# A change to a kernel

A Trainium2 kernel in raw Bass. Each change is traced through the code before it is run; then its result is given, and at the end why.

## The inputs

From the reference program:

~~~python
kernel_name = 'mk_early_fusion_d1_tok_img4096_r4_9c5c8c'
~~~

The reference program's inputs, by name, type and shape:

~~~text
x: float32 [16, 128, 64, 2]
txt: float32 [16, 77, 1024]
L0_tok_log_dt: float32 [128]
L0_tok_B: float32 [128, 64, 2]
L0_tok_inv_A_real: float32 [128, 64]
L0_tok_A_imag: float32 [128, 64]
L0_attn_Wqkv: float32 [1024, 1088]
L0_attn_Wo: float32 [1024, 1024]
L0_ffn_base_W: float32 [1024, 1024]
L0_ffn_base_b: float32 [1024]
L0_ffn_router_W: float32 [15, 1024]
L0_ffn_router_b: float32 [15]
L0_ffn_A: float32 [8, 16, 1024]
L0_ffn_B: float32 [8, 1024, 16]
L0_ffn_expert_map: int32 [15]
~~~

## The kernel

This version passes the check below. Parts that the changes do not touch are left out, as marked.

~~~python
import math
from contextlib import ExitStack
import numpy as np
import concourse.bass as bass
from concourse import mybir
F32, F32R, I32 = mybir.dt.float32, mybir.dt.float32r, mybir.dt.int32
ALU, ACT, AX = mybir.AluOpType, mybir.ActivationFunctionType, mybir.AxisListType
SEQS, CH, STATES = 16, 128, 64
TXT, DM = 77, 1024
S = CH + TXT
TOK = SEQS * S
HEADS, HD = 32, 32
KC = DM // 128
EXPERTS, RANK, ROUTES = 8, 16, 15
ER = EXPERTS * RANK
EPS = 1e-5
AH = DM // 128
ROUND = 1.5 * 2.0 ** 23
TWO_PI = 6.28318
HCH = 16
MIX_STEPS = CH // HCH
QRING = 3
PAIRS = SEQS // 2
PT = 2 * S
SLOTS = 9
BANKS = 3
GH = 8
UNITS = 8
TEXT_ROWS = GH * TXT
PACKS = [(f, min(128, TEXT_ROWS - f)) for f in range(0, TEXT_ROWS, 128)]
PACK_STEP = [0, 2, 3, 5, 6]
MASK_COLS = CH + len(PACKS) * S
TILES = [(0, 0, CH), (0, CH, TXT), (1, 0, CH), (1, CH, TXT)]
FULL = TOK // 128
REST = TOK - FULL * 128
ARW = 144
EARLY = 3
TILES_OUT = FULL + 1
LATER = TILES_OUT - EARLY
RSQRT_GUESS = float(0x5F3759DF)
NEWTON = 3
def wait_count(eng, sem, count):
    if isinstance(count, int) and count <= 0:
        return
    eng.wait_ge(sem, count)
def wait_apart(eng, sem, count, met, met_count=1):
    if isinstance(count, int):
        wait_count(eng, sem, count)
        return
    value = eng.to_reg(count)
    eng.wait_ge(met, met_count)
    eng.wait_ge(sem, value)
class Chain:
    def __init__(self, eng, sem, base=0, met=None):
        self.eng, self.sem, self.base, self.n, self.met = eng, sem, base, 0, met
    def issued(self, ins):
        self.n += 1
        ins.then_inc(self.sem, 1)
    def wait(self, apart=False):
        if apart:
            wait_apart(self.eng, self.sem, self.base + self.n, self.met)
        else:
            self.eng.wait_ge(self.sem, self.base + self.n)
    def done(self, ins, apart=False):
        self.n += 1
        ins.then_inc(self.sem, 1)
        if apart:
            wait_apart(self.eng, self.sem, self.base + self.n, self.met)
        else:
            self.eng.wait_ge(self.sem, self.base + self.n)
RSQRT_LINKS = 1 + 3 * NEWTON
def rsqrt_step(nc, k, y, v, t):
    if k == 0:
        return nc.vector.tensor_scalar(y.bitcast(I32), v.bitcast(I32), -0.5, RSQRT_GUESS, ALU.mult, ALU.add)
    if k % 3 == 1:
        return nc.vector.tensor_tensor(t, y, y, ALU.mult)
    if k % 3 == 2:
        return nc.vector.scalar_tensor_tensor(out=t, in0=t, scalar=-0.5, in1=v, op0=ALU.mult, op1=ALU.mult)
    return nc.vector.scalar_tensor_tensor(out=y, in0=t, scalar=1.5, in1=y, op0=ALU.add, op1=ALU.mult)
def rsqrt_newton(nc, link, y, v, t):
    for k in range(RSQRT_LINKS):
        link(rsqrt_step(nc, k, y, v, t))
def exp_exact(nc, link, y, x, n, r):
    v = nc.vector
    link(v.tensor_scalar(n, x, 1.0 / math.log(2.0), ROUND, ALU.mult, ALU.add))
    link(v.tensor_scalar(n, n, ROUND, None, ALU.subtract))
    link(v.scalar_tensor_tensor(out=r, in0=n, scalar=-0.693359375, in1=x, op0=ALU.mult, op1=ALU.add))
    link(v.scalar_tensor_tensor(out=r, in0=n, scalar=0.693359375 - math.log(2.0), in1=r, op0=ALU.mult, op1=ALU.add))
    link(v.tensor_scalar(y, r, 1.0 / 5040, None, ALU.mult))
    for k in (6, 5, 4, 3, 2, 1):
        link(v.scalar_tensor_tensor(out=y, in0=y, scalar=1.0 / math.factorial(k), in1=r, op0=ALU.add, op1=ALU.mult))
    link(v.tensor_scalar(n.bitcast(I32), n, 2.0 ** 23, 127 * 2.0 ** 23, ALU.mult, ALU.add))
    link(v.scalar_tensor_tensor(out=y, in0=y, scalar=1.0, in1=n, op0=ALU.add, op1=ALU.mult))
def mixer_block(nc, ctx, io, W):
    def sb(name, shape, dt=F32):
        return ctx.enter_context(nc.sbuf_tensor(name, shape, dt))
    def sem(name):
        return ctx.enter_context(nc.semaphore(name))
# ... lines 99 to 107 left out
    Q = sb("Q", [128, QRING, HCH, 128])
    X, X2 = sb("X", [128, 2, HCH, AH, SEQS]), sb("X2", [128, 2, HCH, AH, SEQS])
    Y = sb("Y", [128, 2, HCH, 128])
    def tab_half(i, j):
        return tab[:, i].rearrange("p h a -> p (h a)").rearrange("p (k j c) -> p j k c", j=2, c=HCH * AH)[:, j]
    def tab_bank(k):
        return ps[k][:]
    def mag_b(step, half):
        if step == MIX_STEPS - 1:
            home = (xre, xim)[half][:, 0:CH // 2, :].rearrange("p h c -> p (h c)")
        else:
            home = W["ht"][:, 2 * half + step % 2, :]
        return home.rearrange("p (h b) -> p h b", h=HCH // 2)
    BANKS_STEP = HCH // 4
    HALF = HCH // 2
    ps = [ctx.enter_context(nc.psum_tensor(f"mix_ps{i}", [128, 4, 128], F32)) for i in range(BANKS_STEP)]
    arg = [ctx.enter_context(nc.psum_tensor(f"mix_arg{i}", [128, HALF, 128], F32)) for i in range(2)]
# ... lines 125 to 138 left out
    LDT_IAR, BRE, BIM, AIM = par[:, 0:2], par[:, 2], par[:, 3], par[:, 4]
    DT, ARE, RE, TURNS, DRE, DIM_ = (small[:, i] for i in range(6))
# ... lines 141 to 144 left out
    ROWS = 64
    splits = [X[:, 1].rearrange("p h a c -> p (h a c)")[:, i * MIX_STEPS * ROWS:(i + 1) * MIX_STEPS * ROWS]
              .rearrange("p (s r) -> p s r", r=ROWS) for i in range(2)]
    PIECES = KC + 1
    h_rows = io["h_dram"].rearrange("(c s) (a b) -> a c s b", s=S, b=128)
    def piece(dst, k):
        return dst[:, k * DM:(k + 1) * DM]
    STORED_STEP = 16 * AH
    X_LOADS = 4
    PHASES, COARSE = 3, 2 * HCH * AH
    LAST = MIX_STEPS - 1
    FINE = LAST - 1
    SP_LAST = 5
# ... lines 158 to 162 left out
    with nc.Block() as block:
# ... lines 164 to 200 left out
        def _(act):
            def half_of(x, half):
                return x[:, HALF * half:HALF * half + HALF, :]
            def round_turns(step, half):
                act.wait_ge(turns_done, 2 * step + half + 1)
                if step >= QRING:
                    act.wait_ge(mix_done, (step - QRING + 1) * BANKS_STEP)
                nc.scalar.activation(half_of(Q[:, step % QRING], half), arg[half][:], ACT.Identity, bias=phase[:, 3:4]).then_inc(rounded, 1)
            def wave(step):
                q = Q[:, step % QRING]
                act.wait_ge(frac_ready, 2 * step + 2)
                nc.scalar.activation(q, q, ACT.Sin, scale=-TWO_PI).then_inc(wave_ready, 1)
            def magnitudes(step):
                for half in range(2):
                    act.wait_ge(re_done, 2 * step + half + 1)
                    if step == LAST:
                        act.wait_ge(x_ready, MIX_STEPS // 2)
                        act.wait_ge(x2_ready, MIX_STEPS // 2)
                    elif step >= 2:
                        act.wait_ge(q_ready, 2 * (step - 2) + half + 1)
                    nc.scalar.activation(mag_b(step, half), arg[half][:], ACT.Exp).then_inc(mag_ready, 1)
            act.wait_ge(table_loaded, 48)
            nc.scalar.activation(steps_a[:].rearrange("p i c -> p (i c)"), W["ht"][:, 0, 0:COARSE], ACT.Copy).then_inc(table_ready, 1)
            for i in range(2):
                nc.scalar.activation(steps_r[i], steps_raw[i], ACT.Copy).then_inc(table_ready, 1)
            act.wait_ge(re_ready, 1)
            nc.scalar.activation(TH, RE, ACT.Tanh, scale=0.5).then_inc(tanh_ready, 1)
            for i in range(2):
                act.wait_ge(split_turned, i + 1)
                nc.scalar.activation(args_w[:, i], ps[i][:], ACT.Copy).then_inc(args_ready, 1)
            act.wait_ge(tab_args, 1)
            for j in range(2):
# ... lines 233 to 250 left out
            def hi_piece(k):
                act.wait_ge(w_loaded[k // 3], 16)
                nc.scalar.activation(piece(W["wq_hi"], k), piece(W["wq_lo"], k).bitcast(F32), ACT.Copy).then_inc(w_hi, 1)
            def copy_out(step, q):
                if q == 0 and step == 1:
                    act.wait_ge(tab_ready, 2)
                elif q == 0 and step >= 2:
                    act.wait_ge(y_stored[step % 2], STORED_STEP * (step // 2))
                act.wait_ge(mix_done, step * BANKS_STEP + q + 1)
                nc.scalar.activation(Y[:, step % 2, 4 * q:4 * q + 4, :], ps[q][:], ACT.Copy).then_inc(y_copied, 1)
            def split_at(step, q):
                if step in (2, 4):
                    return [step // 2 - 1] if q == 3 else []
                if step == FINE:
                    return [1 + q] if q else []
                return [FINE - 1 + q] if step == LAST else []
# ... lines 267 to 308 left out
            def lo_piece(k):
                dve.wait_ge(w_hi, k + 1)
                v.tensor_tensor(piece(W["wq_lo"], k), piece(W["wq_lo"], k).bitcast(F32), piece(W["wq_hi"], k).bitcast(F32), ALU.subtract).then_inc(w_lo, 1)
            def fraction(step):
                for half in range(2):
                    hs = slice(HALF * half, HALF * half + HALF)
                    dve.wait_ge(rounded, 2 * step + half + 1)
                    q = Q[:, step % QRING, hs]
                    v.scalar_tensor_tensor(out=q, in0=q, scalar=ROUND, in1=arg[half][:], op0=ALU.subtract, op1=ALU.subtract).then_inc(frac_ready, 1)
# ... lines 318 to 331 left out
            def waves(step):
                dve.wait_ge(wave_ready, step + 1)
                for half in range(2):
                    hs = slice(HALF * half, HALF * half + HALF)
                    dve.wait_ge(mag_ready, 2 * step + half + 1)
                    v.tensor_tensor(Q[:, step % QRING, hs], Q[:, step % QRING, hs], mag_b(step, half), ALU.mult).then_inc(q_ready, 1)
# ... lines 338 to 415 left out
            def powers(step, half, kind, done):
                rows = slice(step % 2 * ROWS, step % 2 * ROWS + ROWS)
                for i in range(2):
                    last = nc.tensor.matmul(arg[half][:, 4 * i:4 * i + 4, :], args_w[rows, kind, step // 2, :],
                                            steps_r[half][rows, i * 512:(i + 1) * 512], start=True, stop=True)
                last.then_inc(done, 1)
            def turns(step, half):
                if step >= 1:
                    pe.wait_ge(mag_ready, 2 * (step - 1) + half + 1)
                powers(step, half, 0, turns_done)
            def decay(step, half):
                pe.wait_ge(frac_ready, 2 * step + half + 1)
                powers(step, half, 1, re_done)
            def mix(step, q):
                pe.wait_ge(q_ready, 2 * step + q // 2 + 1)
                if step >= 1:
                    pe.wait_ge(y_copied, BANKS_STEP * (step - 1) + q + 1)
                for j in range(4 * q, 4 * q + 4):
                    for x, first in ((X, True), (X2, False)):
                        last = nc.tensor.matmul(ps[q][:, j % 4, :], x[:, step % 2, j].rearrange("p a c -> p (a c)"),
                                                Q[:, step % QRING, j, :], start=first, stop=not first)
                last.then_inc(mix_done, 1)
# ... lines 438 to 443 left out
            def coarse(kind, i, bank):
                for step in range(MIX_STEPS):
                    rows = slice(step % 2 * ROWS, step % 2 * ROWS + ROWS)
                    last = nc.tensor.matmul(ps[bank + step % 2][:, step // 2, :], args_w[rows, kind, step // 2, :], steps_a[rows, i, :],
                                            start=True, stop=True)
                last.then_inc(tab_args, 1)
# ... lines 450 to 478 left out
def attention_block(nc, ctx, io, W):
    def sb(name, shape, dt=F32):
        return ctx.enter_context(nc.sbuf_tensor(name, shape, dt))
    def pb(name, shape):
        return ctx.enter_context(nc.psum_tensor(name, shape, F32))
    def sem(name):
        return ctx.enter_context(nc.semaphore(name))
# ... lines 486 to 493 left out
    QR = 3 * HD + 4
    Qs = sb("Qs", [128, 2, GH, PT], F32R)
    Ks = sb("Ks", [128, 2, 2, S + 1], F32R)
    vT = sb("vT", [128, PT])
    V0, V1 = sb("V0", [128, 2, HD]), sb("V1", [128, 2, HD])
    Qt = sb("Qt", [128, 2, TEXT_ROWS], F32R)
    mask = sb("mask", [128, MASK_COLS])
    P, Pt = sb("P", [128, 2, GH, CH]), sb("Pt", [128, 2, len(PACKS), S])
    HALF_PACKS = [[k for k, at in enumerate(PACK_STEP) if at // 4 == half] for half in range(2)]
    nmax, den, rden = (sb(n, [128, 2, 2, 4 + max(len(k) for k in HALF_PACKS)]) for n in ("nmax", "den", "rden"))
    PTI, PTT = sb("PTI", [128, 2, GH, CH]), sb("PTT", [128, 2, 2, TEXT_ROWS])
    crow = PTI[:, 1].rearrange("p h t -> p (h t)")[:, 0:16 + 4 * (S + 1)]
    att = sb("att", [128, 2, 2, S])
    sc = [pb(f"sc{i}", [128, 512]) for i in range(2)]
    pt = [pb(f"pt{i}", [128, 512]) for i in range(2)]
    av = pb("av", [128, 512])
    pr = [pb(f"pr{i}", [128, 512]) for i in range(BANKS)]
    const_loaded, const_ready = sem("att_const_loaded"), sem("att_const_ready")
    h_loaded = W["h_loaded"]
    chain = sem("att_dve_chain")
    xn_ready = sem("xn_ready")
    main_done, main_hi, main_read = sem("main_done"), sem("main_hi"), sem("main_read")
    ln_turned, ln_hi, ln_read = sem("ln_turned"), sem("ln_hi"), sem("ln_read")
    vt_turned, vt_read = sem("vt_turned"), sem("vt_read")
    q_stacked = [sem("q_stacked0"), sem("q_stacked1")]
    text_packed = sem("text_packed")
    scores_done, scores_biased, exp_done = sem("scores_done"), sem("scores_biased"), sem("exp_done")
    recip_done, probs_ready = sem("recip_done"), sem("probs_ready")
    transposed, pT_copied = sem("transposed"), sem("pT_copied")
    av_done, att_copied = sem("av_done"), sem("att_copied")
    att_stored = [sem("att_stored0"), sem("att_stored1")]
    wo_loaded = [sem(f"wo_loaded{i}") for i in range(KC + 1)]
    rows_ready = sem("rows_ready")
    ta_loaded, res_loaded = [sem(f"ta_loaded{i}") for i in range(EARLY)], [sem(f"res_loaded{i}") for i in range(EARLY)]
    ta_hi, ta_lo, half_done, half_read, res_stored = sem("ta_hi"), sem("ta_lo"), sem("half_done"), sem("half_read"), sem("res_stored")
    wo_hi, wo_lo = sem("wo_hi"), sem("wo_lo")
    SCALE = HD ** -0.5
    STACKS = 3
    MAIN = [("q", 0), ("q", 1), ("q", 2), "kv", ("q", 3), ("q", 4), ("q", 5), ("q", 6), ("q", 7)]
    Q_SLOT = [MAIN.index(("q", k)) for k in range(KC)]
    KV_SLOT = MAIN.index("kv")
    MAIN_BANK = [0, 1, 0, 1, 0, 1, 0, 1, 2]
    VT_BANK = 2
    V_SLOT = 6
    LN_SLOT = SLOTS - 1
    LN_AT, LN_BANK, FIRST_BANK = [0, 1, 3, 4, 6, 8, 10, 12], [0, 1, 0, 1, 1, 1, 1, 1], [i % BANKS for i in range(KC)]
    def ln_chunk(slot, i, after):
        at = (slot - LN_SLOT) % SLOTS * GH + i - after
        return LN_AT.index(at) if at in LN_AT else None
    def ln_pair(p, slot, first, last):
        if slot == LN_SLOT:
            return p + 1 if last is False else None
        return p if not first and last is not None else None
    def banks_of(p):
        return FIRST_BANK if isinstance(p, int) and p == 0 else LN_BANK
    def last_in(banks, bank):
        return max(i for i in range(KC) if banks[i] == bank)
    SCORE_SLOT = [5, 6, 7, 8, 9, 10, 11, 12]
    def att_unit(slot, lag):
        for back in range(2):
            if slot + back * SLOTS - lag in SCORE_SLOT:
                return back, SCORE_SLOT.index(slot + back * SLOTS - lag)
        return None
    WO_PIECES = len(MAIN)
    WO_RING = 4
    SPLIT_AT = [GH * (n + 1) + 4 + 3 * h for n in range(WO_PIECES - 1) for h in range(2)] + [GH * SLOTS + 4, GH * SLOTS + 7]
    LO_AFTER = 2
    def wo_piece(last, slot, i, after=0):
        turn = GH * slot + i - after + (GH * SLOTS if last is None else 0)
        return SPLIT_AT.index(turn) if last in (True, None) and turn in SPLIT_AT else None
    OUT_FROM, HALVES = 4, 2 * EARLY
    A_HI_AT, A_LO_AT = [0, 12, 28], [2, 14, 30]
    RES_SLOT = [1, 2, 3]
    PACK_TEXT_AT = 5
    aT = [[w[:, :, r * 128:(r + 1) * 128] for w in xT] for r in range(2)]
    def out_half(slot, i, after=0):
        at = GH * slot + i - OUT_FROM - after
        return (at // KC, at % KC) if 0 <= at < HALVES * KC else (None, None)
    def part_of(w, n):
        if MAIN[n] == "kv":
            return w[:, KC * DM:(KC + 1) * DM].rearrange("p (k m) -> p k m", k=KC)
        j = MAIN[n][1]
        return w[:, 0:KC * DM].rearrange("p (k m) -> p k m", k=KC)[:, :, 128 * j:128 * j + 128]
    def wo_stage(n):
        return ht[:, n % WO_RING, :].rearrange("p (k m) -> p k m", k=KC)
    def half_of(x, half):
        return x[:, half * KC // 2:(half + 1) * KC // 2, :]
    def visit(body):
        def run():
            for p in range(PAIRS):
                body(p, p == 0, p == PAIRS - 1)
            body(PAIRS, False, None)
        return run
    def slots(p, first, last):
        for slot in range(SLOTS):
            def unit(lag, slot=slot):
                found = att_unit(slot, lag)
                if found is None:
                    return None
                back, j = found
                if (back and first) or (not back and last is None):
                    return None
                return (p - back, j)
            yield slot, (MAIN[slot] if last is not None else None), unit(0), unit(1), unit(2)
    def next_unit(p, slot, first, last):
        found = att_unit(slot, -1)
        if found is None or (found[0] and first) or (not found[0] and last is None):
            return None
        return p - found[0], found[1]
    def pack_of(i):
        return PACK_STEP.index(i) if i in PACK_STEP else None
    def columns(j, i):
        half, k = i // 4, pack_of(i)
        return (j % 2, half, slice(i % 4, i % 4 + 1)), None if k is None else (j % 2, half, slice(4 + k - HALF_PACKS[half][0], 5 + k - HALF_PACKS[half][0]))
    with nc.Block() as block:
        @block.sync
        def _(sp):
            def load_h(p, s):
                c, t0, n = TILES[s]
                r0 = p * PT + (c * S + t0)
                sp.dma_start(ht[0:n, s, :], io["h_dram"][bass.ds(r0, n), :]).then_inc(h_loaded[s], 16)
            def stack_q(p, k):
                g, r = k // 2, k % 2
                wait_apart(sp, main_read, SLOTS * p + Q_SLOT[k] + 1, const_loaded, 32)
                wait_count(sp, scores_done, 64 * p + 16 * g - 16)
                for row, src in ((0, q_hi), (HD, q_hi), (2 * HD, q_lo)):
                    sp.dma_start(Qs[row:row + HD, g % 2, 4 * r:4 * r + 4, :].bitcast(F32),
                                 src[:, r, :].bitcast(F32)).then_inc(q_stacked[r], 16)
            def store_att(p, j):
                g, b = j // 2, j % 2
                sp.wait_ge(att_copied, 8 * p + j + 1)
                dst = io["att_dram"].rearrange("(k p) t -> p k t", p=128)[:, 2 * g:2 * g + 2, bass.ds(p * PT + b * S, S)]
                sp.dma_start(dst, att[:, b, :, :]).then_inc(att_stored[b], 16)
            def load_wo(n):
                if n >= WO_RING:
                    sp.wait_ge(wo_lo, 2 * (n - WO_RING + 1))
                if MAIN[n] == "kv":
                    src = io["BT"].rearrange("p (k m) -> p k m", k=KC)
                else:
                    j = MAIN[n][1]
                    src = io["Wo"][j]
                sp.dma_start(wo_stage(n), src).then_inc(wo_loaded[n], 16)
            def load_at(t, par, done):
                sp.dma_start(W["at"][:, par], io["att_dram"].rearrange("(k p) t -> p k t", p=128)[:, :, t * 128:(t + 1) * 128]).then_inc(done, 16)
            def load_res(t):
                sp.dma_start(ht[:, RES_SLOT[t], :], io["h_dram"][t * 128:(t + 1) * 128, :]).then_inc(res_loaded[t], 16)
            def store_res(t):
                sp.wait_ge(half_read, 2 * t + 2)
                sp.dma_start(io["h_dram"][t * 128:(t + 1) * 128, :], ht[:, RES_SLOT[t], :]).then_inc(res_stored, 16)
            def body(p, first, last):
                for slot, main, sj, tj, aj in slots(p, first, last):
                    if slot == 1 and last is False:
                        sp.wait_ge(ln_turned, KC * p + KC)
# ... lines 647 to 678 left out
                    if slot == 0 and not first:
                        stack_q(p - 1, 7)
                    if aj is not None:
                        store_att(*aj)
            sp.dma_start(mask[:], io["mask"]).then_inc(const_loaded, 16)
            sp.dma_start(crow[96:100, :], io["rows"]).then_inc(const_loaded, 16)
# ... lines 685 to 692 left out
        def _(pe):
            def scores(p, j, i):
                g, b = j // 2, j % 2
                if i == 0:
                    for q in q_stacked:
                        pe.wait_ge(q, 16 * STACKS * (4 * p + g + 1))
                    pe.wait_ge(text_packed, 8 * p + j + 1)
                    if j == 0:
                        pe.wait_ge(main_read, SLOTS * p + KV_SLOT + 1)
                    if isinstance(p, int) and p + j == 0:
                        pe.wait_ge(rows_ready, 3)
                n = 64 * p + 8 * j + i
                wait_count(pe, scores_biased, n - 1)
                bank, q = sc[i % 2], Qs[0:QR, g % 2, i, b * S:(b + 1) * S]
                lasts = nc.tensor.matmul(bank[:, 0:CH], q[:, 0:CH], Ks[0:QR, g // 2, b, 0:CH], start=True, stop=True)
                k = pack_of(i)
                if k is not None:
                    f, n = PACKS[k]
                    lasts = nc.tensor.matmul(bank[0:n, CH:CH + S + 1], Qt[0:QR, b, f:f + n], Ks[0:QR, g // 2, b, :], start=True, stop=True)
                lasts.then_inc(scores_done, 1)
            def turn(p, j, i):
                if i % 4 == 0:
                    pe.wait_ge(probs_ready, 16 * p + 2 * j + i // 4 + 1)
                wait_count(pe, pT_copied, 64 * p + 8 * j + i - 1)
                bank = pt[i % 2]
                lastt = nc.tensor.transpose(bank[:, 0:CH], P[:, j % 2, i, :], ident[:])
                k = pack_of(i)
                if k is not None:
                    n, src = PACKS[k][1], Pt[:, j % 2, k, :]
                    nc.tensor.transpose(bank[:, CH:CH + n], src[0:n, 0:CH], ident[0:n, 0:n])
                    lastt = nc.tensor.transpose(bank[0:TXT, 2 * CH:2 * CH + n], src[0:n, CH:S], ident[0:n, 0:n])
                lastt.then_inc(transposed, 1)
            def values(p, j):
                b, o = j % 2, av
                pe.wait_ge(pT_copied, 64 * p + 8 * (j + 1))
                wait_count(pe, att_copied, 8 * p + j)
                if j == 0:
                    pe.wait_ge(vt_read, p + 1)
                for q in range(4):
                    out = o[32 * q:32 * q + 32, 0:2 * S].rearrange("p (c t) -> p c t", c=2)
                    nc.tensor.matmul(out[:, :, 0:CH], V0[:, b, :], PTI[:, j % 2, q:q + 5:4, :], start=True, stop=True)
                for q in range(4):
                    out = o[32 * q:32 * q + 32, 0:2 * S].rearrange("p (c t) -> p c t", c=2)
                    nc.tensor.matmul(out[:, :, CH:S], V0[:, b, :], PTT[:, j % 2, 0].rearrange("p (h t) -> p h t", t=TXT)[:, q:q + 5:4, :],
                                     start=True, stop=False)
                for q in range(4):
                    out = o[32 * q:32 * q + 32, 0:2 * S].rearrange("p (c t) -> p c t", c=2)
                    last = nc.tensor.matmul(out[:, :, CH:S], V1[0:TXT, b, :], PTT[0:TXT, j % 2, 1].rearrange("p (h t) -> p h t", t=TXT)[:, q:q + 5:4, :],
                                            start=False, stop=True)
                last.then_inc(av_done, 1)
            def three(out, w, cols, i):
                for m, (a, x) in enumerate(((0, 0), (0, 1), (1, 0))):
                    last = nc.tensor.matmul(out, w[a][:, i, cols], xT[x][:, i, :], start=(i == 0 and m == 0),
                                            stop=(i == KC - 1 and m == 2))
                return last
            def turn_ln(p, i):
                banks = banks_of(p)
                if i == 0:
                    pe.wait_ge(xn_ready, 4 * p + 4)
                if banks[i] in banks[:i]:
                    pe.wait_ge(ln_read, KC * p + max(k for k in range(i) if banks[k] == banks[i]) + 1)
                else:
                    wait_count(pe, main_read, SLOTS * p - 2 + banks[i])
                for s, (c, t0, n) in enumerate(TILES):
                    at = c * S + t0
                    last = nc.tensor.transpose(pr[banks[i]][:, at:at + n], ht[0:n, s, i * 128:(i + 1) * 128], ident[0:n, 0:n])
                last.then_inc(ln_turned, 1)
            def turn_v(p):
                wait_apart(pe, main_read, SLOTS * p, const_ready)
                for c in range(2):
                    nc.tensor.transpose(pr[VT_BANK][:, 64 * c:64 * c + HD], vT[96:128, c * S:c * S + CH], ident[96:128, 96:128])
                    last = nc.tensor.transpose(pr[VT_BANK][0:TXT, 64 * c + HD:64 * c + 2 * HD],
                                               vT[96:128, c * S + CH:(c + 1) * S], ident[96:128, 96:128])
                last.then_inc(vt_turned, 1)
# ... lines 767 to 804 left out
            def body(p, first, last):
                for slot, main, sj, tj, aj in slots(p, first, last):
                    for i in range(GH):
                        if sj is not None:
                            scores(*sj, i)
                        turning = tj if i >= 4 else aj
                        if turning is not None:
                            turn(*turning, (i + 4) % GH)
                        if main is not None:
                            main_step(p, slot, main, i)
# ... lines 815 to 817 left out
                        if chunk is not None and pair is not None:
                            turn_ln(pair, chunk)
                        if i == 6 and aj is not None:
                            values(*aj)
            pe.wait_ge(const_ready, 1)
            for i in range(KC):
                turn_ln(0, i)
            visit(body)()
        @block.scalar
        def _(act):
            def exp_head(p, j, i):
                act.wait_ge(scores_biased, 64 * p + 8 * j + i + 1)
                head, pack = columns(j, i)
                rows = [(CH, P[:, j % 2, i, :], head)]
                if pack is not None:
                    rows.append((PACKS[pack_of(i)][1], Pt[:, j % 2, pack_of(i), :], pack))
                for n, x, at in rows:
                    at = (slice(0, n),) + at
                    last = nc.scalar.activation(x[0:n], x[0:n], ACT.Exp, scale=-1.0, bias=nmax[at], accum_out=den[at])
                last.then_inc(exp_done, 1)
            def pack_text(p, j):
                g, b = j // 2, j % 2
                for q in q_stacked:
                    act.wait_ge(q, 16 * STACKS * (4 * p + g + 1))
                if p + j == 0:
                    act.wait_ge(rows_ready, 3)
                wait_count(act, scores_done, 64 * p + 8 * (j - 1))
                nc.scalar.activation(Qt[0:QR, b].rearrange("p (h t) -> p h t", t=TXT), Qs[0:QR, g % 2, :, b * S + CH:(b + 1) * S].bitcast(F32),
                                     ACT.Copy).then_inc(text_packed, 1)
            def a_hi(t):
                act.wait_ge(ta_loaded[t], 16)
                if t >= 2:
                    act.wait_ge(half_done, 2 * (t - 1))
                nc.scalar.activation(aT[t % 2][0], W["at"][:, t % 2], ACT.Copy).then_inc(ta_hi, 1)
            def hi_ln(p, i):
                act.wait_ge(ln_turned, KC * p + i + 1)
                nc.scalar.activation(xT[0][:, i, :], pr[banks_of(p)[i]][:, 0:PT], ACT.Copy).then_inc(ln_hi, 1)
            def hi_part(p, slot):
                what, src = MAIN[slot], pr[MAIN_BANK[slot]]
                act.wait_ge(main_done, SLOTS * p + slot + 1)
                if what == "kv":
# ... lines 859 to 861 left out
                    for v in range(2):
                        nc.scalar.activation(Ks[0:96, v, :, 0:S], src[0:96, 0:PT].rearrange("p (b t) -> p b t", b=2), ACT.Copy)
                    nc.scalar.activation(vT[96:128, :], src[96:128, 0:PT], ACT.Copy).then_inc(main_hi, 1)
                else:
                    k = what[1]
                    wait_count(act, q_stacked[k % 2], 16 * STACKS * (4 * p + k // 2))
                    nc.scalar.activation(q_hi[:, k % 2, :], src[:, 0:PT], ACT.Copy, scale=-SCALE).then_inc(main_hi, 1)
            def body(p, first, last):
                for slot, main, sj, tj, aj in slots(p, first, last):
                    for i in range(GH):
                        if i == 0 and slot == 0 and not first:
                            hi_part(p - 1, SLOTS - 1)
                        if i == 0 and slot >= 1 and main is not None:
                            hi_part(p, slot - 1)
                        chunk, pair = ln_chunk(slot, i, 1), ln_pair(p, slot, first, last)
                        if chunk is not None and pair is not None:
                            hi_ln(pair, chunk)
                        if sj is not None:
                            exp_head(*sj, i)
                        if i == PACK_TEXT_AT and next_unit(p, slot, first, last) is not None:
                            pack_text(*next_unit(p, slot, first, last))
                        k = wo_piece(last, slot, i)
                        if k is not None:
                            act.wait_ge(wo_loaded[k // 2], 16)
                            nc.scalar.activation(half_of(part_of(W["wq_hi"], k // 2), k % 2), half_of(wo_stage(k // 2), k % 2),
                                                 ACT.Copy).then_inc(wo_hi, 1)
                        if last is None and GH * slot + i in A_HI_AT:
                            a_hi(A_HI_AT.index(GH * slot + i))
                        if i == 6 and aj is not None:
                            q, j = aj
                            act.wait_ge(av_done, 8 * q + j + 1)
                            wait_count(act, att_stored[j % 2], 16 * (4 * q + j // 2))
                            nc.scalar.activation(att[:, j % 2].rearrange("p c t -> p (c t)"), av[:, 0:2 * S], ACT.Copy).then_inc(att_copied, 1)
            act.wait_ge(const_ready, 1)
            for i in range(KC):
                hi_ln(0, i)
            visit(body)()
        APPLY_AT = [(5, 1), (5, 0), (6, 0), (7, 0)]
        CHAINS, TEXT_CHAINS = 8 + 4 + 1 + RSQRT_LINKS, 4 + 2
        @block.gpsimd
        def _(pool):
            def apply_ln(p, s):
                n = TILES[s][2]
                if s == 0:
                    pool.wait_ge(rows_ready, 3)
                    pool.wait_ge(chain, CHAINS * (p + 1) - TEXT_CHAINS)
                nc.gpsimd.tensor_scalar(ht[0:n, s, :], ht[0:n, s, :], mv[0:n, s, 0:1], rstd[0:n, s:s + 1],
                                        ALU.subtract, ALU.mult).then_inc(xn_ready, 1)
            def body(p, first, last):
                for slot, main, sj, tj, aj in slots(p, first, last):
                    for unit, half in ((tj, 1), (sj, 0)):
                        if last is False and (slot, half) in APPLY_AT:
                            apply_ln(p + 1, APPLY_AT.index((slot, half)))
# ... lines 915 to 920 left out
                        packs = HALF_PACKS[half]
                        w, r = Pt[:, j % 2, packs[0]:packs[-1] + 1, :], rden[:, j % 2, half, 4:4 + len(packs)]
                        lastp = nc.gpsimd.tensor_tensor(w, w, r.unsqueeze(2).to_broadcast((128, len(packs), S)), ALU.mult)
                        lastp.then_inc(probs_ready, 1)
            nc.gpsimd.memset(Ks[:].bitcast(F32), 0.0).then_inc(rows_ready, 1)
# ... lines 926 to 932 left out
        RECIP_AT = (5, 2)
        LO_AT, KV_LO_AT = 1, 3
        STATS_AT, RSTD_RATE = 14, 1
        @block.vector
        def _(dve):
            v = nc.vector
            def bias_head(p, j, i):
                wait_apart(dve, scores_done, 64 * p + 8 * j + i + 1, const_loaded, 32)
                head, pack = columns(j, i)
                lastv = v.tensor_tensor_reduce(P[:, j % 2, i, :], sc[i % 2][:, 0:CH], mask[:, 0:CH], 1.0, 3.0e38,
                                               ALU.add, ALU.min, nmax[(slice(0, CH),) + head])
                if pack is not None:
                    k = pack_of(i)
                    n = PACKS[k][1]
                    lastv = v.tensor_tensor_reduce(Pt[0:n, j % 2, k, :], sc[i % 2][0:n, CH:CH + S], mask[0:n, CH + k * S:CH + (k + 1) * S], 1.0, 3.0e38,
                                                   ALU.add, ALU.min, nmax[(slice(0, n),) + pack])
                lastv.then_inc(scores_biased, 1)
            def recip(p, j, half):
                dve.wait_ge(exp_done, 64 * p + 8 * j + 4 * half + 4)
                v.reciprocal(rden[:, j % 2, half], den[:, j % 2, half]).then_inc(recip_done, 1)
            def copy_turned(p, j, i):
                dve.wait_ge(transposed, 64 * p + 8 * j + i + 1)
                if i == 0:
                    wait_count(dve, av_done, 8 * p + j - 1)
                lastc = v.tensor_copy(PTI[:, j % 2, i, :], pt[i % 2][:, 0:CH])
                k = pack_of(i)
                if k is not None:
                    f, n = PACKS[k]
                    lastc = v.tensor_copy(PTT[:, j % 2, :, f:f + n], pt[i % 2][:, CH:3 * CH].rearrange("p (c t) -> p c t", c=2)[:, :, 0:n])
                lastc.then_inc(pT_copied, 1)
            def a_lo(t, half):
                dve.wait_ge(ta_hi, t + 1)
                v.tensor_tensor(half_of(aT[t % 2][1], half), half_of(W["at"][:, t % 2], half), half_of(aT[t % 2][0], half).bitcast(F32),
                                ALU.subtract).then_inc(ta_lo, 1)
            def add_half(half):
                t, cols = half // 2, slice(512 * (half % 2), 512 * (half % 2) + 512)
                dve.wait_ge(half_done, half + 1)
                dve.wait_ge(res_loaded[t], 16)
                v.tensor_tensor(ht[:, RES_SLOT[t], cols], pr[half % BANKS][:, 0:512], ht[:, RES_SLOT[t], cols], ALU.add).then_inc(half_read, 1)
            def lo_ln(p, i):
                dve.wait_ge(ln_hi, KC * p + i + 1)
                v.tensor_tensor(xT[1][:, i, :], pr[banks_of(p)[i]][:, 0:PT], xT[0][:, i, :].bitcast(F32), ALU.subtract).then_inc(ln_read, 1)
            def lo_part(p, slot):
                what, src = MAIN[slot], pr[MAIN_BANK[slot]]
                dve.wait_ge(main_hi, SLOTS * p + slot + 1)
                if what == "kv":
                    rows = src[HD:2 * HD, 0:PT].rearrange("p (b t) -> p b t", b=2)
                    for var in range(2):
                        at = Ks[HD:2 * HD, var, :, 0:S]
                        lastv = v.tensor_tensor(at, rows, at.bitcast(F32), ALU.subtract)
                    lastv.then_inc(main_read, 1)
                else:
# ... lines 985 to 987 left out
            def copy_v(p):
                dve.wait_ge(vt_turned, p + 1)
                wait_count(dve, av_done, 8 * p)
                src = pr[VT_BANK][:, 0:128].rearrange("p (b t d) -> p b t d", b=2, t=2)
                v.tensor_copy(V0[:], src[:, :, 0, :])
                v.tensor_copy(V1[0:TXT], src[0:TXT, :, 1, :]).then_inc(vt_read, 1)
            def ln_stats(p, step, link):
                s, part = step // 3, step % 3
                n = TILES[s][2]
                if part == 0:
                    dve.wait_ge(h_loaded[s], 16 * (p + 1))
                if part < 2:
                    link.issued(v.bn_stats(stats[0:n, s, part, :], ht[0:n, s, 512 * part:512 * part + 512]))
                else:
                    link.wait(apart=link.met is not None)
                    link.issued(v.bn_aggr(mv[0:n, s, :], stats[0:n, s].rearrange("p a b -> p (a b)")))
            def ln_rstd(step, link):
                link.wait()
                if step == 0:
                    link.issued(v.tensor_scalar(veps[:], mv[:, :, 1], EPS, None, ALU.add))
                else:
                    link.issued(rsqrt_step(nc, step - 1, rstd[:], veps[:], rtmp[:]))
            def ln_apply(p, s, link, tiles=1):
                n = TILES[s][2]
                if s == 0:
                    link.wait()
                v.tensor_scalar(ht[0:n, s, :], ht[0:n, s, :], mv[0:n, s, 0:1], rstd[0:n, s:s + 1],
                                ALU.subtract, ALU.mult).then_inc(xn_ready, tiles)
            def body(p, first, last):
                link = Chain(dve, chain, CHAINS * (p + 1) - TEXT_CHAINS if last is False else 0, const_ready)
                for slot, main, sj, tj, aj in slots(p, first, last):
                    for i in range(GH):
                        chunk, pair = ln_chunk(slot, i, 2), ln_pair(p, slot, first, last)
# ... lines 1021 to 1067 left out
            dve.wait_ge(const_loaded, 32)
            v.memset(PTI[:, 0, 0, 0:1], 0.0).then_inc(const_ready, 1)
            for i in range(KC):
                lo_ln(0, i)
            visit(body)()
def mlp_block(nc, ctx, io, W):
    def sb(name, shape, dt=F32):
        return ctx.enter_context(nc.sbuf_tensor(name, shape, dt))
    def pb(name):
        return ctx.enter_context(nc.psum_tensor(name, [128, 512], F32))
    def sem(name):
        return ctx.enter_context(nc.semaphore(name))
    ident = W["ident"]
    PIECES = KC + 2
    COLS = ARW + DM
    TURN_AT = 5
    CHUNKS = [(0, 390), (390, 780), (780, COLS)]
    w_hi, w_lo = sb("w2_hi", [128, KC, COLS], F32R), sb("w2_lo", [128, KC, COLS], F32R)
    def w2_part(w, k):
        if k < KC:
            return w[:, k, ARW:COLS]
        half = (k - KC) * KC // 2
        return w[:, half:half + KC // 2, 0:ARW]
    RESIDUAL_AFTER = 6
    def raw(k):
        return w2_part(w_lo, k).bitcast(F32)
    def part(hi_lo, off, n, w):
        return [t[:, off:off + n * w].rearrange("p (k m) -> p k m", k=n) for t in hi_lo]
# ... lines 1096 to 1100 left out
    at, a_loaded = W["at"], W["a_loaded"]
# ... lines 1102 to 1112 left out
    OUT_AT = [(max(lo, ARW) - lo, slice(max(lo, ARW) - ARW, hi - ARW)) for lo, hi in CHUNKS]
# ... lines 1114 to 1124 left out
    def visit(eng, body):
        size = lambda u: 0 if u > FULL else (REST if u == LATER - 1 else 128)
        pairs = (LATER - 3) // 2
        for u in range(2):
            body(u, u % 2, u // 2, 128, 128, 128)
        with eng.Fori(1, pairs) as i:
            for par in range(2):
                body(i * 2 + par, par, i, 128, 128, 128)
        for u in range(2 * pairs, FULL + 1):
            body(u, u % 2, u // 2, size(u), size(u + 1), size(u + 2))
    def attends(u):
        return not isinstance(u, int) or u < LATER
    def rows(u, par):
        if attends(u) or u == FULL:
            return h2[:, par, :]
        return at[:, u % 2].rearrange("p k t -> p (k t)")
    def row0(u):
        return ((u + EARLY) if attends(u) else (u - LATER)) * 128
    with nc.Block() as block:
        @block.sync
        def _(sp):
            def load_att(t, par, n):
                wait_count(sp, a_lo, t - 1)
                sp.dma_start(at[:, par, :, 0:n], io["att_dram"].rearrange("(k p) t -> p k t", p=128)[:, :, bass.ds(row0(t), n)]).then_inc(a_loaded[par], 16)
            def load_res(t, par, n):
                sp.dma_start(rows(t, par)[0:n, :], io["h_dram"][bass.ds(row0(t), n), :]).then_inc(r_loaded[par], 16)
# ... lines 1151 to 1178 left out
            def three(bank, n, lhs, w, cols, K, start=True, stop=True, between=None, between_at=KC // 2, reopen=False):
                for k in range(K):
                    if k == between_at and between is not None:
                        between()
                    for m, (a, b) in enumerate(((0, 0), (0, 1), (1, 0))):
                        last = nc.tensor.matmul(bank[0:n, 0:cols.stop - cols.start], lhs[a][:, k, 0:n], w[b][:, k, cols],
                                                start=(start and k == 0 and m == 0), stop=(stop and k == K - 1 and m == 2),
                                                skip_group_check=reopen)
                return last
            def turn_z(t, n):
                pe.wait_ge(z_ready, t + 1)
                nc.tensor.transpose(z_ps[:, 0:n], z[0:n, :], ident[0:n, 0:n]).then_inc(zT_done, 1)
            def attn_out(t, par, n, between=None):
                a = [w[:, par] for w in aT]
                first = isinstance(t, int) and t == 0
                if first:
                    pe.wait_ge(first_lo, 1)
                else:
                    pe.wait_ge(a_lo, t + 1)
                wait_count(pe, wo_read, t)
                three(wo_ps[0], n, a, wo, slice(0, 512), KC, between=(lambda: pe.wait_ge(a_lo, 1)) if first else None)
                if between is not None:
                    between()
                three(wo_ps[1], n, a, wo, slice(512, 1024), KC).then_inc(wo_done, 1)
            def transpose_x(t, n, half):
                if half == 0:
                    pe.wait_ge(x_ready, t + 1)
                    wait_count(pe, xT_lo, 2 * t)
                for q in range(4):
                    last = nc.tensor.transpose(x_ps[half][:, 128 * q:128 * q + n], xn[0:n, (4 * half + q) * 128:(4 * half + q + 1) * 128], ident[0:n, 0:n])
                last.then_inc(xT_done, 1)
# ... lines 1210 to 1217 left out
                def turns():
                    if not ahead:
                        turn_z(t, n)
                    if n1:
                        transpose_x(t + 1, n1, 0)
# ... lines 1223 to 1239 left out
        def _(act):
            def x_hi(t, n):
                for half in range(2):
                    act.wait_ge(xT_done, 2 * t + half + 1)
                    src = x_ps[half][:, :].rearrange("p (q t) -> p q t", q=4)[:, :, 0:n]
                    nc.scalar.activation(xT[0][:, 4 * half:4 * half + 4, 0:n], src, ACT.Copy).then_inc(xT_hi, 1)
            def a_first(half, done):
                k = slice(half * KC // 2, (half + 1) * KC // 2)
                nc.scalar.activation(aT[0][:, 0, k, :], at[:, 0, k, :], ACT.Copy).then_inc(done, 1)
            def a_split(half_t, t, par, n):
                act.wait_ge(a_loaded[par], 16 * half_t + 16)
                wait_count(act, wo_done, t - 1)
                nc.scalar.activation(aT[0][:, par, :, 0:n], at[:, par, :, 0:n], ACT.Copy).then_inc(a_hi, 1)
            def body(t, par, half_t, n, n1, n2):
                act.wait_ge(logits_ready, t + 1)
                nc.scalar.activation(ex[0:n], lg[0:n], ACT.Exp, bias=nm[0:n, 0:1], accum_out=dn[0:n, 0:1]).then_inc(exp_ready, 1)
                act.wait_ge(zT_done, t + 1)
                nc.scalar.activation(zT[0][:, 0:n], z_ps[:, 0:n], ACT.Copy).then_inc(zT_hi, 1)
                if n2 and attends(t + 2):
                    a_split(half_t + 1, t + 2, par, n2)
                if n1:
                    x_hi(t + 1, n1)
# ... lines 1262 to 1265 left out
            for k in range(PIECES):
                act.wait_ge(w_loaded[k], 16)
                nc.scalar.activation(w2_part(w_hi, k), raw(k), ACT.Copy).then_inc(hi_split, 1)
            x_hi(0, 128)
            visit(act, body)
        @block.gpsimd
        def _(pool):
            def add_bias(t, par, n):
                pool.wait_ge(x_ready, t + 1)
                nc.gpsimd.tensor_tensor(rows(t, par)[0:n, :], rows(t, par)[0:n, :], base_b[0:n, :], ALU.add).then_inc(biased, 1)
            def body(t, par, half_t, n, n1, n2):
                if n1:
                    add_bias(t + 1, 1 - par, n1)
            pool.wait_ge(const_loaded, 48)
            add_bias(0, 0, 128)
            visit(pool, body)
        LINKS = (5 + RSQRT_LINKS) + 9
        @block.vector
        def _(dve):
# ... lines 1285 to 1300 left out
            def lo_first(half, ready, done):
                k = slice(half * KC // 2, (half + 1) * KC // 2)
                dve.wait_ge(ready, 1)
                v.tensor_tensor(aT[1][:, 0, k, :], at[:, 0, k, :], aT[0][:, 0, k, :].bitcast(F32), ALU.subtract).then_inc(done, 1)
            def att_lo(t, par, n):
                dve.wait_ge(a_hi, t + 1)
                v.tensor_tensor(aT[1][:, par, :, 0:n], at[:, par, :, 0:n], aT[0][:, par, :, 0:n].bitcast(F32), ALU.subtract).then_inc(a_lo, 1)
            def x_lo(t, n, half):
                dve.wait_ge(xT_hi, 2 * t + half + 1)
                src = x_ps[half][:, :].rearrange("p (q t) -> p q t", q=4)[:, :, 0:n]
                c = slice(4 * half, 4 * half + 4)
                v.tensor_tensor(xT[1][:, c, 0:n], src, xT[0][:, c, 0:n].bitcast(F32), ALU.subtract).then_inc(xT_lo, 1)
            def add_base(t, par, n, i):
                at_col, cols = OUT_AT[i]
                dve.wait_ge(base_done, 3 * t + i + 1)
                x = rows(t, par)[0:n, cols]
                return v.tensor_tensor(x, base_ps[i][0:n, at_col:at_col + cols.stop - cols.start], x, ALU.add)
# ... lines 1318 to 1372 left out
def build(nc, io):
    with ExitStack() as whole:
        W = {"ident": whole.enter_context(nc.sbuf_tensor("ident", [128, 128], F32))}
        W["ht"] = whole.enter_context(nc.sbuf_tensor("ht", [128, 4, DM], F32))
        W["h_loaded"] = [whole.enter_context(nc.semaphore(f"h_loaded{i}")) for i in range(4)]
        for n in ("wq_hi", "wq_lo"):
            W[n] = whole.enter_context(nc.sbuf_tensor(n, [128, (KC + 1) * DM], F32R))
        with ExitStack() as ctx:
            mixer_block(nc, ctx, io, W)
        W["at"] = whole.enter_context(nc.sbuf_tensor("at", [128, 2, KC, 128], F32))
        W["a_loaded"] = [whole.enter_context(nc.semaphore(f"a_loaded{i}")) for i in range(2)]
# ... lines 1384 to 1403 left out
        both = np.stack([pos[0] if late == 0 else zero, pos[0] if late == 1 else zero])
# ... lines 1405 to 1409 left out
        at = CH + pack * S + CH
# ... lines 1411 to 1429 left out
def kernel(**inputs):
# ... lines 1431 to 1457 left out
    for name, a in laid.items():
        a = np.ascontiguousarray(a)
        arrays[f"in_{name}"] = a
        io[name] = nc.dram_tensor(f"in_{name}", a.shape, mybir.dt.from_np(a.dtype), kind="ExternalInput").ap()
    io["h_dram"] = nc.dram_tensor("h_dram", (TOK, DM), F32, kind="Internal").ap()
    io["att_dram"] = nc.dram_tensor("att_dram", (DM, TOK), F32, kind="Internal").ap()
    io["wqkv_dram"] = nc.dram_tensor("wqkv_dram", (128, (KC + 1) * DM), F32, kind="Internal").ap()
    io["base_dram"] = nc.dram_tensor("base_dram", (DM, DM), F32, kind="Internal").ap()
    io["arw_dram"] = nc.dram_tensor("arw_dram", (128, KC, ARW), F32, kind="Internal").ap()
    io["out"] = nc.dram_tensor("out_0", (TOK, DM), F32, kind="ExternalOutput").ap()
# ... lines 1468 to 1471 left out
~~~

## The check

Each version is built for the chip and then run in the instruction-level simulator with its race detector on. The run must end, and the outputs must be finite and agree with the reference within bounds. A version can fail by a data race, a semaphore race, a deadlock, NaN or inf, wrong values, a read of memory that it has not written, or a refusal by the build. The simulator fills memory that was never written with NaN and refuses most reads of bytes that still belong to an earlier tile.

## Change 1, to the kernel above

~~~diff
--- before.py
+++ after.py
@@ -516,7 +516,7 @@
     ln_turned, ln_hi, ln_read = sem("ln_turned"), sem("ln_hi"), sem("ln_read")
     vt_turned, vt_read = sem("vt_turned"), sem("vt_read")
     q_stacked = [sem("q_stacked0"), sem("q_stacked1")]
-    text_packed = sem("text_packed")
+    text_packed, head_copied = sem("text_packed"), sem("head_copied")
     scores_done, scores_biased, exp_done = sem("scores_done"), sem("scores_biased"), sem("exp_done")
     recip_done, probs_ready = sem("recip_done"), sem("probs_ready")
     transposed, pT_copied = sem("transposed"), sem("pT_copied")
@@ -602,6 +602,8 @@
         return p - found[0], found[1]
     def pack_of(i):
         return PACK_STEP.index(i) if i in PACK_STEP else None
+    def packs_upto(i):
+        return sum(at <= i for at in PACK_STEP)
     def columns(j, i):
         half, k = i // 4, pack_of(i)
         return (j % 2, half, slice(i % 4, i % 4 + 1)), None if k is None else (j % 2, half, slice(4 + k - HALF_PACKS[half][0], 5 + k - HALF_PACKS[half][0]))
@@ -713,7 +715,8 @@
             def turn(p, j, i):
                 if i % 4 == 0:
                     pe.wait_ge(probs_ready, 16 * p + 2 * j + i // 4 + 1)
-                wait_count(pe, pT_copied, 64 * p + 8 * j + i - 1)
+                wait_count(pe, head_copied, 64 * p + 8 * j + i - 1)
+                wait_count(pe, pT_copied, len(PACKS) * (8 * p + j) + packs_upto(i - 2))
                 bank = pt[i % 2]
                 lastt = nc.tensor.transpose(bank[:, 0:CH], P[:, j % 2, i, :], ident[:])
                 k = pack_of(i)
@@ -724,7 +727,8 @@
                 lastt.then_inc(transposed, 1)
             def values(p, j):
                 b, o = j % 2, av
-                pe.wait_ge(pT_copied, 64 * p + 8 * (j + 1))
+                pe.wait_ge(head_copied, 64 * p + 8 * (j + 1))
+                pe.wait_ge(pT_copied, len(PACKS) * (8 * p + j + 1))
                 wait_count(pe, att_copied, 8 * p + j)
                 if j == 0:
                     pe.wait_ge(vt_read, p + 1)
@@ -835,6 +839,11 @@
                     at = (slice(0, n),) + at
                     last = nc.scalar.activation(x[0:n], x[0:n], ACT.Exp, scale=-1.0, bias=nmax[at], accum_out=den[at])
                 last.then_inc(exp_done, 1)
+            def copy_head(p, j, i):
+                act.wait_ge(transposed, 64 * p + 8 * j + i + 1)
+                if i == 0:
+                    wait_count(act, av_done, 8 * p + j - 1)
+                nc.scalar.activation(PTI[:, j % 2, i, :], pt[i % 2][:, 0:CH], ACT.Copy).then_inc(head_copied, 1)
             def pack_text(p, j):
                 g, b = j // 2, j % 2
                 for q in q_stacked:
@@ -878,6 +887,9 @@
                             hi_ln(pair, chunk)
                         if sj is not None:
                             exp_head(*sj, i)
+                        turning = tj if i >= 4 else aj
+                        if turning is not None:
+                            copy_head(*turning, (i + 4) % GH)
                         if i == PACK_TEXT_AT and next_unit(p, slot, first, last) is not None:
                             pack_text(*next_unit(p, slot, first, last))
                         k = wo_piece(last, slot, i)
@@ -951,15 +963,14 @@
                 dve.wait_ge(exp_done, 64 * p + 8 * j + 4 * half + 4)
                 v.reciprocal(rden[:, j % 2, half], den[:, j % 2, half]).then_inc(recip_done, 1)
             def copy_turned(p, j, i):
+                k = pack_of(i)
+                if k is None:
+                    return
                 dve.wait_ge(transposed, 64 * p + 8 * j + i + 1)
                 if i == 0:
                     wait_count(dve, av_done, 8 * p + j - 1)
-                lastc = v.tensor_copy(PTI[:, j % 2, i, :], pt[i % 2][:, 0:CH])
-                k = pack_of(i)
-                if k is not None:
-                    f, n = PACKS[k]
-                    lastc = v.tensor_copy(PTT[:, j % 2, :, f:f + n], pt[i % 2][:, CH:3 * CH].rearrange("p (c t) -> p c t", c=2)[:, :, 0:n])
-                lastc.then_inc(pT_copied, 1)
+                f, n = PACKS[k]
+                v.tensor_copy(PTT[:, j % 2, :, f:f + n], pt[i % 2][:, CH:3 * CH].rearrange("p (c t) -> p c t", c=2)[:, :, 0:n]).then_inc(pT_copied, 1)
             def a_lo(t, half):
                 dve.wait_ge(ta_hi, t + 1)
                 v.tensor_tensor(half_of(aT[t % 2][1], half), half_of(W["at"][:, t % 2], half), half_of(aT[t % 2][0], half).bitcast(F32),
~~~

### Trace

1. Hunks in order.
 - `head_copied` is a new semaphore.
 - `packs_upto(i)` counts the entries of `PACK_STEP = [0, 2, 3, 5, 6]` that are at most `i`.
 - `turn` (TensorE) waits on `head_copied` and on `pT_copied` with new counts before it writes `pt[i % 2]`.
 - `values` (TensorE) waits on both before it reads `PTI` and `PTT`.
 - `copy_head` (ScalarE) is new: it reads `pt[i % 2][:, 0:CH]`, writes `PTI[:, j % 2, i, :]` and increments `head_copied`.
 - ScalarE's `body` calls it after `exp_head`.
 - `copy_turned` (VectorE) returns when a head has no pack; otherwise it copies only the `PTT` part and increments `pT_copied`.

2. Are the `head_copied` counts right? Each head gives one increment, so head number n = 64p+8j+i raises it to n+1. `turn` of n reuses the bank of n-2 and waits for `64 * p + 8 * j + i - 1` = n-1, which is reached when head n-2 has been copied. At p=0, j=0, i=0 the count is -1 and is skipped; i=1 gives 0 and is skipped; i=2 gives 1. At p=7, j=7, i=7 the wait is 510, the copy of head 509. The count holds.

3. Are the `pT_copied` counts right? `TEXT_ROWS` = 8*77 = 616, so `PACKS` has five entries, the last of 104 rows. Each unit gives five increments.
 - At i=0 and 1, `packs_upto` gives 0 and the wait is 5*(8p+j): every pack of earlier units, including the last one at step 6 (bank 0).
 - At i=2 it is +1, pack step 0. At i=4, +2 (steps 0, 2). At i=5, +3, which adds step 3 on bank 1. At i=7, +4, which adds step 5.
 - Step 6 is covered at i=0 of the next unit.
 
 VectorE's pack read of a bank is therefore finished before TensorE writes it again. This closes with `packs_upto(i - 2)`.

4. Is `PTT` protected against `values` of unit j-2? The guard `if i == 0: wait_count(dve, av_done, 8 * p + j - 1)` now sits behind the early return. `PACK_STEP[0]` is 0, so i=0 always has a pack and the wait is kept for every unit. ScalarE has the same wait for `PTI`. `values` waits for 64p+8(j+1) heads and 5(8p+j+1) packs, so both producers are complete.

5. Does moving the writer of `PTI` expose its other users? VectorE's `v.memset(PTI[:, 0, 0, 0:1], 0.0)` increments `const_ready`, and ScalarE starts with `act.wait_ge(const_ready, 1)`. `crow` lies in `PTI[:, 1]`; its consumers are partly in left-out lines, but the first `scores` waits for `rows_ready` 3, and a ScalarE write to that half follows `transposed`, hence follows that wait on TensorE. Closed as far as printed.

6. Does `P` lose an ordering? `bias_head` of unit j+2 writes `P[:, j % 2, i]` after `scores_done` for that head. On TensorE, the transpose of head i of unit j was issued a slot earlier (position i+4), and the Trainium skill's TensorE page states that MATMULs complete in program order, a transpose being a MATMUL. The order comes through `scores_done`, not through the removed copy.

7. Can ScalarE's new wait close a cycle? At position (slot, i) ScalarE waits for the transpose that TensorE issues at the same position, ahead of `main_step`, `turn_ln` and `values`. Heads 0..3 of a unit are turned at i=4..7 of the slot after its scores; they need `probs_ready` half 0, hence `exp_done` of heads 0..3 in the earlier slot and `recip`. Heads 4..7 come at i=0..3 of the slot after that, needing half 1, whose reciprocal belongs to position 2 of the preceding slot.
 `hi_part` and `hi_ln` stand before `copy_head` on ScalarE. At i=6, `values` needs head 7, copied at i=3 of that slot. `pack_text` at i=5 serves `scores` of the next slot. Everything awaited lies at the same or an earlier position, and no cycle appears; `main_step` and part of VectorE's body are left out.

8. Are the new operands legal? ScalarE may read PSUM as fp32 and write SBUF as fp32; shapes are 128 by 128 on both sides. Each semaphore of the change has a single incrementing engine, so no wait on it can be met by a foreign increment.

9. What orders the two readers of one `pt` bank? Each `pt` tensor is `[128, 512]` fp32, 2048 bytes per partition, one full bank. At i=0 of unit 0, TensorE raises `transposed` to 1 with its last transpose. ScalarE holds `act.wait_ge(transposed, 64 * p + 8 * j + i + 1)` and then reads `pt[0][:, 0:CH]`, bytes 0..511 on 128 partitions. VectorE holds `dve.wait_ge(transposed, 64 * p + 8 * j + i + 1)` and then reads `pt[0][:, CH:3 * CH]`, bytes 512..1535 of the same bank, on all 128 partitions.
 Both wait for the same value. VectorE does not wait for `head_copied`, and ScalarE does not wait for `pT_copied`. The two semaphores meet only on TensorE, two heads later.

10. Does disjointness of the columns close it? The Trainium skill's PSUM page says two engines on the same bank and quadrant at once collide, reads against reads included, even at disjoint columns, and that hardware does not arbitrate. The column split is no protection, and all four quadrants are shared. Before the change VectorE made both copies in its own queue, so the pair did not exist.

11. How often does it occur? At i = 0, 2, 3, 5, 6 of every unit: five times in each of 64 units, 320 in all. At i = 1, 4, 7 only ScalarE reads. A middle trip, p=3, j=4, i=3: `transposed` 228 releases both engines on `pt[1]`. At p=7, j=7, i=6, 511 releases both on `pt[0]`.

12. Weighing. Counts, hazards on `PTI`, `PTT` and `P`, and progress hold on the printed lines. What remains is the unordered ScalarE and VectorE access to one `pt` bank, already present at the first transposed head. Both accesses are reads, so the values agree if the check follows only bytes; counted by bank, it is a conflict. The forecast is a PSUM bank conflict at the first pack, with a real chance that two reads are let through.

Verdict before the run: it fails with a data race (chance of passing: 34 in 100).

### Result

The version failed with a data race.

~~~text
PsumBankConflict: PSUM bank conflict (core 0): Activation READ(pt0) and the earlier DVE READ(pt0) both use PSUM bank 2, partitions 0-31, and nothing orders them: the earlier instruction is DVE instruction #258 and engine Activation is only synchronized with DVE instructions through #257.
Prior Instruction I-12704 : DVE TensorCopy wait:S[transposed]>=1 out=[dt.float32@PTT_set:[[2464, 128], [616, 2], [1, 128]]] in=[dt.float32@pt0_set+128:[[512, 128], [1, 256]]]  update:S[pT_copied]++1
Current Instruction I-8913 : ACT Activation wait:S[transposed]>=1 out=[dt.float32@PTI_set:[[2048, 128], [1, 128]]] in=[dt.float32@pt0_set:[[512, 128], [1, 128]], 0, 1, 0] func=ActivationFunctionType.Copy  update:S[head_copied]++1
~~~

## Trying a fix

Step 9 found this: the message's ScalarE READ(pt0) in `copy_head` and VectorE READ(pt0), DVE instruction #258, both wait only for `transposed` 1. ScalarE must also wait for that head's `pT_copied`; the reverse wait could cycle through `exp_head`, since VectorE's body is left out.

~~~diff
--- before.py
+++ after.py
@@ -844,4 +844,6 @@
                 if i == 0:
                     wait_count(act, av_done, 8 * p + j - 1)
+                if pack_of(i) is not None:
+                    act.wait_ge(pT_copied, len(PACKS) * (8 * p + j) + packs_upto(i))
                 nc.scalar.activation(PTI[:, j % 2, i, :], pt[i % 2][:, 0:CH], ACT.Copy).then_inc(head_copied, 1)
             def pack_text(p, j):
~~~

The wait is 1 at the first head and 320 at the last pack, exactly that head's VectorE read. Reuse of the bank stays guarded by both waits in `turn`. The new risk is a cycle with left-out VectorE lines, but `exp_head` already waits for VectorE at the same position, and printed VectorE waits point to earlier ScalarE work. A pass is likely; a hidden second fault is the main doubt. Chance of passing: 86 in 100.

The patched version passed the check.

The run confirms that one ScalarE wait on `pT_copied` clears the conflict and builds no deadlock, but not that the reverse wait would cycle; that rested on left-out VectorE lines. The patched version was not run on a chip. The patch cures the fault and keeps `copy_head` for every head. It gives up the overlap of the two reads at the five pack heads, and later ScalarE work queues behind that wait.

## Why change 1 failed

The rule comes from both the message and the Trainium skill's PSUM page: two engines may not touch one bank and quadrant at once, reads against reads and disjoint columns included. In the original kernel VectorE made both copies in its one queue. A chip would be harmed where the reads overlap: the page reports `PSUM_COLLISION` and wrong data for ScalarE-read against VectorE-read. This kernel was not run on one.

The trace in hindsight. The forecast before the first run was right. Step 9 decided it, with step 10 supplying the rule.

Step 6 is false in "the transpose of head i of unit j was issued a slot earlier (position i+4)". That holds for heads 0..3 only. With `SCORE_SLOT` 5 to 12, heads 4..7 of unit j are transposed at positions 0..3 of slot 7+j, for j up to 5 the slot that also scores unit j+2, which is four positions earlier; for j of 6 and 7 the next writer of that `P` half is scored one slot later still, so its conclusion stands.

The first result settles step 12's doubt that "two reads are let through": they are not. Step 7 rested partly on left-out VectorE and `main_step` lines, and step 5 on left-out consumers of `crow`; the patched version's pass showed no fault in either.

To carry over. When part of a PSUM evacuation moves from VectorE to ScalarE, check that a wait orders the two engines' accesses wherever both touch one bank and quadrant; disjoint columns do not separate them, even when both only read.
